# A change to a kernel

A Trainium2 kernel in raw Bass. Each change is traced through the code before it is run; then its result is given, and at the end why.

## The kernel

This version passes the check below.

~~~python
from contextlib import ExitStack
import concourse.bass as bass
from concourse import mybir
ALU = mybir.AluOpType
ACT = mybir.ActivationFunctionType
AX = mybir.AxisListType
F32 = mybir.dt.float32
BF16 = mybir.dt.bfloat16
U8 = mybir.dt.uint8
I32 = mybir.dt.int32
RMAX = bass.bass_isa.ReduceOp.max
P = 128
SLOPE = (0.2, 0.2, 0.01, 0.2)
ELU, NONE, RELU = "elu", "none", "relu"
OUTPUT = (ELU, ELU, NONE, RELU)
EPS = 1e-5
TINY = 1e-38
MAGIC = float(0x5F3759DF)
def build(nc, x, adj, ent, W0, a0, W1, a1, a2, a3, out):
    N, F = x.shape
    NB = N // P
    SB = 4
    NS = NB // SB
    CW = SB * P
    F1 = F + 1
    RING = 4
    CHUNK = 1024
    NCH = N // CHUNK
    LAYERS = 4
    ctx = ExitStack()
    with ctx:
        def sb(name, shape, dt):
            return ctx.enter_context(nc.sbuf_tensor(name, shape, dt))
        def ps(name):
            return ctx.enter_context(nc.psum_tensor(name, [P, 512], F32))
        def sem(name):
            return ctx.enter_context(nc.semaphore(name))
        h = [sb("h0", [P, NB, F1], F32), sb("h1", [P, NB, F1], F32)]
        agg = sb("agg", [P, NB, F1], F32)
        tmp = sb("tmp", [P, NB, F1], F32)
        identf = sb("identf", [P, P], F32)
        identb = sb("identb", [P, P], BF16)
        onesf = sb("onesf", [P, P], F32)
        picks = sb("picks", [65, P], BF16)
        wmat = sb("wmat", [F, 2, F], F32)
        acol = sb("acol", [F, LAYERS, 2], F32)
        arep = sb("arep", [F, P], F32)
        wt = sb("wt", [F, 2, F], F32)
        wrow = sb("wrow", [P, LAYERS, 2, F], F32)
        E = sb("E", [F1, 2, F1], F32)
        colsum = sb("colsum", [F1, P], F32)
        meanrow = sb("meanrow", [P, F1], F32)
        scol = sb("scol", [P, NB], F32)
        dcol = sb("dcol", [P, NB], F32)
        ycol = sb("ycol", [P, NB], F32)
        st = sb("st", [P, 8, NB], F32)
        ext = sb("ext", [P, 4], F32)
        exta = sb("exta", [P, 4], F32)
        drow = sb("drow", [P, N], F32)
        nat = sb("nat", [P, 2, SB, N], BF16)
        junk = sb("junk", [P, CHUNK], BF16)
        rmax = sb("rmax", [P, SB, NCH], F32)
        sm = sb("sm", [P, 8, SB], F32)
        diag = sb("diag", [P, 2, SB, P], F32)
        xrow = sb("xrow", [P, CW], F32)
        s2hi = sb("s2hi", [65, CW], BF16)
        s2r = sb("s2r", [65, CW], F32)
        s2mid = sb("s2mid", [65, CW], BF16)
        s2rows = sb("s2rows", [65, CW], BF16)
        U = sb("U", [P, RING, CW], F32)
        stg = sb("stg", [P, 2, NB, CW], U8)
        numT = sb("numT", [F1, CW], F32)
        Wp = [ps(f"Wp{i}") for i in range(RING)]
        acc = ps("acc")
        rowp = [ps("rowp0"), ps("rowp1")]
        natp = ps("natp")
        maskT = nc.dram_tensor("maskT", [NB, P, N], U8, kind="Internal").ap()
        loaded = sem("loaded")
        consts = sem("consts")
        setup_pe = sem("setup_pe")
        setup_dve = sem("setup_dve")
        setup_act = sem("setup_act")
        hready = sem("hready")
        stored = [sem("stored0"), sem("stored1")]
        out_ready = sem("out_ready")
        adj_v = adj.rearrange("(p b) j -> b p j", b=NB)
        nat_j = nat[:, :, :, :].rearrange("p h k (j b) -> p h k b j", b=NB)
        drow_b = drow[:, :].rearrange("p (j b) -> p b j", b=NB)
        x_v = x.rearrange("(p b) f -> p b f", b=NB)
        ent_v = ent.rearrange("(p b) f -> p b f", b=NB)
        out_v = out.rearrange("(p b) f -> p b f", b=NB)
        mask_v = maskT.rearrange("b p i -> p b i")
        L = []
        for l in range(LAYERS):
            L.append({n: sem(f"{n}_{l}") for n in (
                "ext_ready", "ext_all", "diag_d", "drow_mm", "drow_ok", "cs_mm", "cs_ok", "mr_mm", "mr_ok",
                "landed0", "landed1", "landed2", "landed3", "landed4", "landed5", "landed6", "landed7",
                "binned", "diag_ok", "rows_mm", "rows_ev", "res_ok", "rows_ok", "turned", "saved",
                "w_full", "u_full", "p_full", "acc_full", "numt_ok", "nat_mm", "agg_ok",
                "elu_in", "elu_out", "layer")})
        block = ctx.enter_context(nc.Block())
        def src(l):
            return 1 if l == 0 else (l + 1) % 2
        def res(l):
            return 0 if l == 0 else (l + 1) % 2
        def dst(l):
            return 0 if l == 0 else l % 2
        @block.sync
        def _(sp):
            sp.dma_start(h[0][:, :, 0:F], x_v).then_inc(loaded, 16)
            sp.dma_start(h[1][:, :, 0:F], ent_v).then_inc(loaded, 16)
            sp.dma_start(wmat[:, 0, :], W0).then_inc(loaded, 16)
            sp.dma_start(wmat[:, 1, :], W1).then_inc(loaded, 16)
            for l, a in enumerate((a0, a1, a2, a3)):
                for t in range(2):
                    sp.dma_start(acol[:, l, t:t + 1], a[F * t:F * t + F, :]).then_inc(loaded, 16)
            for half in range(2):
                sp.sem_inc(stored[half], 16)
            for l in range(LAYERS):
                S = L[l]
                with sp.Fori(0, N - 2 * CW + 1, 2 * CW) as i0:
                    for half in range(2):
                        sp.wait_ge(S["saved"], i0 + (half + 1) * CW)
                        sp.dma_start(mask_v[:, :, bass.ds(i0 + half * CW, CW)], stg[:, half]).then_inc(
                            stored[half], 16)
            sp.wait_ge(L[LAYERS - 1]["layer"], 1)
            sp.dma_start(out_v, h[dst(LAYERS - 1)][:, :, 0:F]).then_inc(out_ready, 16)
            sp.wait_ge(out_ready, 16)
            for half in range(2):
                sp.wait_ge(stored[half], 16 + 16 * NS // 2 * LAYERS)
        @block.gpsimd
        def _(pool):
            nc.gpsimd.memset(identf[:], 0.0).then_inc(consts, 1)
            pool.wait_ge(consts, 1)
            nc.gpsimd.affine_select(out=identf[:], in_=identf[:], compare_op=ALU.not_equal, fill=1.0, base=0,
                                    pattern=[[-1, P]], channel_multiplier=1).then_inc(consts, 1)
            for l in range(LAYERS):
                S = L[l]
                def load(s, half):
                    for k in range(SB):
                        pool.dma_start(nat[:, half, k, :], adj_v[s * SB + k]).then_inc(
                            S[f"landed{half * SB + k}"], 16)
                if l:
                    pool.wait_ge(L[l - 1]["layer"], 1)
                load(0, 0)
                pool.wait_ge(S["ext_ready"], 1)
                nc.gpsimd.partition_all_reduce(exta[:, 0:2], ext[:, 0:2], P, RMAX).then_inc(S["ext_all"], 1)
                with pool.Fori(0, NS // 2) as J:
                    pool.wait_ge(S["turned"], J * 2 * NB + NB)
                    load(J * 2 + 1, 1)
                    pool.wait_ge(S["turned"], J * 2 * NB + 2 * NB)
                    load((J * 2 + 2) % NS, 0)
        @block.tensor
        def _(pe):
            pe.wait_ge(setup_dve, 1)
            for m in range(2):
                nc.tensor.matmul(rowp[0][0:F, F * m:F * m + F], wmat[:, m, :], identf[0:F, 0:F],
                                 start=True, stop=True).then_inc(setup_pe, 1)
            for l in range(LAYERS):
                for t in range(2):
                    n = 2 * l + t
                    pe.wait_ge(setup_dve, 2 + n)
                    rhs = wt[:, l, :] if l < 2 else identf[0:F, 0:F]
                    nc.tensor.matmul(rowp[1][:, 0:F], arep[:, :], rhs, start=True, stop=True).then_inc(setup_pe, 1)
            for l in range(LAYERS):
                S = L[l]
                V = h[src(l)]
                e = E[:, 1 if l == 1 else 0, :]
                pe.wait_ge(hready, l + 1)
                pe.sem_inc(S["turned"], NB)
                for b in range(NB):
                    mm = nc.tensor.matmul(natp[0:F1, 0:P], V[:, b, :], onesf[:, :], start=(b == 0), stop=(b == NB - 1))
                mm.then_inc(S["cs_mm"], 1)
                pe.wait_ge(S["cs_ok"], 1)
                nc.tensor.matmul(natp[:, 0:F1], colsum[:, :], e, start=True, stop=True).then_inc(S["mr_mm"], 1)
                for c in range(N // CW):
                    pe.wait_ge(S["diag_d"], c + 1)
                    if c >= 2:
                        pe.wait_ge(S["drow_ok"], c - 1)
                    nc.tensor.matmul(rowp[c % 2][:, :], onesf[:, :], diag[:, c % 2], start=True, stop=True).then_inc(
                        S["drow_mm"], 1)
                with pe.Fori(0, NS // 2) as J:
                    for half in range(2):
                        s = J * 2 + half
                        pe.wait_ge(S["diag_ok"], s + 1)
                        for q in range(2):
                            mm = nc.tensor.matmul(rowp[q][:, :], onesf[:, :], diag[:, q], start=True, stop=True)
                        mm.then_inc(S["rows_mm"], 1)
                        pe.wait_ge(S["binned"], s * SB + SB)
                        for t in range(NB + 3):
                            if t < NB:
                                for k in range(SB):
                                    mm = nc.tensor.matmul(Wp[t % RING][:, P * k:P * k + P], nat_j[:, half, k, t, :],
                                                          identb[:, :], start=(k == 0), stop=True,
                                                          skip_group_check=True)
                                mm.then_inc(S["turned"], 1)
                            if 0 <= t - 1 < NB:
                                if t == 1:
                                    pe.wait_ge(S["rows_ok"], s + 1)
                                pe.wait_ge(S["saved"], (s * NB + t) * (CW // NB))
                                nc.tensor.matmul(Wp[(t - 1) % RING][:, :], picks[:, :], s2rows[:, :], start=False,
                                                 stop=True, skip_group_check=True).then_inc(S["w_full"], 1)
                            if 0 <= t - 3 < NB:
                                b = t - 3
                                pe.wait_ge(S["p_full"], s * NB + b + 1)
                                mm = nc.tensor.matmul(acc[0:F1, :], V[:, b, :], U[:, b % RING, :], start=(b == 0),
                                                      stop=(b == NB - 1))
                        mm.then_inc(S["acc_full"], 1)
                        pe.wait_ge(S["numt_ok"], s + 1)
                        for k in range(SB):
                            mm = nc.tensor.matmul(natp[:, F1 * k:F1 * k + F1], numT[:, P * k:P * k + P], e,
                                                  start=True, stop=True)
                        mm.then_inc(S["nat_mm"], 1)
        @block.scalar
        def _(act):
            for l in range(LAYERS):
                S = L[l]
                act.wait_ge(S["cs_mm"], 1)
                nc.scalar.activation(colsum[:, :], natp[0:F1, 0:P], ACT.Copy).then_inc(S["cs_ok"], 1)
                act.wait_ge(S["mr_mm"], 1)
                nc.scalar.activation(meanrow[:, :], natp[:, 0:F1], ACT.Copy).then_inc(S["mr_ok"], 1)
                for c in range(N // CW):
                    act.wait_ge(S["drow_mm"], c + 1)
                    nc.scalar.activation(drow_b[:, SB * c:SB * c + SB, :],
                                         rowp[c % 2][:, :].rearrange("p (b j) -> p b j", b=SB), ACT.Copy).then_inc(
                        S["drow_ok"], 1)
                with act.Fori(0, NS // 2) as J:
                    for half in range(2):
                        s = J * 2 + half
                        act.wait_ge(stored[half], 16 * NS // 2 * l + 16 * J + 16)
                        act.wait_ge(S["rows_mm"], s + 1)
                        nc.scalar.activation(s2hi[:, :], rowp[0][0:65, :], ACT.Copy).then_inc(S["rows_ev"], 1)
                        nc.scalar.activation(s2rows[0:1, :], rowp[0][0:1, :], ACT.Copy).then_inc(S["rows_ev"], 1)
                        nc.scalar.activation(xrow[:, :], rowp[1][:, :], ACT.Copy).then_inc(S["rows_ev"], 1)
                        for t in range(NB + 2):
                            if t < NB:
                                act.wait_ge(S["turned"], s * NB + t + 1 + NB)
                                nc.scalar.activation(stg[:, half, t, :], Wp[t % RING][:, :], ACT.Relu,
                                                     bias=1.0).then_inc(S["saved"], CW // NB)
                            if t >= 2:
                                b = t - 2
                                act.wait_ge(S["u_full"], s * NB + b + 1)
                                nc.scalar.activation(U[:, b % RING, :], U[:, b % RING, :], ACT.Exp,
                                                     bias=dcol[:, b:b + 1]).then_inc(S["p_full"], 1)
                        act.wait_ge(S["acc_full"], s + 1)
                        nc.scalar.activation(numT[:, :], acc[0:F1, :], ACT.Copy).then_inc(S["numt_ok"], 1)
                        act.wait_ge(S["nat_mm"], s + 1)
                        nc.scalar.activation(agg[:, bass.ts(s, SB), :],
                                             natp[:, 0:SB * F1].rearrange("p (k f) -> p k f", k=SB),
                                             ACT.Copy).then_inc(S["agg_ok"], 1)
                if OUTPUT[l] == ELU:
                    act.wait_ge(S["elu_in"], 1)
                    nc.scalar.activation(tmp[:, :, 0:F], tmp[:, :, 0:F], ACT.Exp).then_inc(S["elu_out"], 1)
        @block.vector
        def _(dve):
            v = nc.vector
            def then_drain(_):
                dve.drain()
            def rows_of(col, n):
                return col.unsqueeze(2).to_broadcast([P, n, F])
            def scores(l):
                for t, (node, col) in enumerate(((h[res(l)], scol), (h[src(l)], dcol))):
                    v.tensor_tensor(tmp[:, :, 0:F], node[:, :, 0:F],
                                    wrow[:, l, t, :].unsqueeze(1).to_broadcast([P, NB, F]), ALU.mult)
                    dve.drain()
                    v.tensor_reduce(col[:, :], tmp[:, :, 0:F], AX.X, ALU.add)
                    dve.drain()
                v.tensor_scalar(ycol[:, :], dcol[:, :], -(1.0 - SLOPE[l]), None, ALU.mult)
                v.tensor_reduce(ext[:, 0:1], dcol[:, :], AX.X, ALU.max)
                v.tensor_reduce(ext[:, 1:2], dcol[:, :], AX.X, ALU.min, negate=True)
                dve.drain().then_inc(L[l]["ext_ready"], 1)
            v.memset(onesf[:], 1.0)
            v.memset(picks[:], 0.0)
            v.memset(s2rows[:], 0.0)
            for b in range(2):
                v.memset(h[b][:, :, F:F1], 1.0)
            dve.drain()
            for r in (0, 32, 64):
                v.memset(picks[r:r + 1, :], 1.0)
            dve.wait_ge(consts, 2)
            v.tensor_copy(identb[:], identf[:])
            dve.wait_ge(loaded, 16 * 12)
            for m in range(2):
                v.tensor_copy(E[:, m, :], identf[0:F1, 0:F1])
            dve.drain()
            v.tensor_copy(E[0:F, 1, 0:F], wmat[:, 1, :])
            dve.drain().then_inc(setup_dve, 1)
            dve.wait_ge(setup_pe, 2)
            v.tensor_copy(wt[:, :, :], rowp[0][0:F, 0:2 * F].rearrange("p (m f) -> p m f", m=2))
            for l in range(LAYERS):
                for t in range(2):
                    n = 2 * l + t
                    v.tensor_scalar(arep[:, :], onesf[0:F, :], acol[:, l, t:t + 1], None, ALU.mult)
                    dve.drain().then_inc(setup_dve, 1)
                    dve.wait_ge(setup_pe, 3 + n)
                    v.tensor_copy(wrow[:, l, t, :], rowp[1][:, 0:F])
                    dve.drain()
            scores(0)
            dve.drain().then_inc(hready, 1)
            for l in range(LAYERS):
                S = L[l]
                slope = SLOPE[l]
                for c in range(NB // SB):
                    if c >= 2:
                        dve.wait_ge(S["drow_mm"], c - 1)
                    v.tensor_tensor(diag[:, c % 2], identf[:, :].unsqueeze(1).to_broadcast([P, SB, P]),
                                    dcol[:, SB * c:SB * c + SB].unsqueeze(2).to_broadcast([P, SB, P]),
                                    ALU.mult).then_inc(S["diag_d"], 1)
                dve.wait_ge(S["ext_all"], 1)
                v.tensor_tensor(ext[:, 2:3], exta[:, 0:1], exta[:, 1:2], ALU.add)
                dve.drain()
                v.tensor_scalar(ext[:, 3:4], ext[:, 2:3], -2.0, -256.0, ALU.mult, ALU.add)
                v.tensor_scalar(exta[:, 2:3], exta[:, 1:2], -1.0, None, ALU.mult)
                dve.drain()
                dve.wait_ge(S["drow_ok"], N // CW)
                dve.wait_ge(S["drow_mm"], N // CW)
                def binarise(half, k, turn):
                    dve.wait_ge(S[f"landed{half * SB + k}"], turn)
                    v.tensor_scalar(nat[:, half, k, :], nat[:, half, k, :], 0.0, ext[:, 3:4], ALU.is_le, ALU.mult)
                    dve.drain().then_inc(S["binned"], 1)
                def row_max(half, k, c):
                    dve.drain()
                    v.tensor_tensor_reduce(junk[:, :], nat[:, half, k, CHUNK * c:CHUNK * c + CHUNK],
                                           drow[:, CHUNK * c:CHUNK * c + CHUNK], 1.0, -3.0e38, ALU.add, ALU.max,
                                           rmax[:, k, c:c + 1])
                def row_terms(s):
                    dve.drain()
                    v.tensor_reduce(sm[:, 0, :], rmax[:, :, :], AX.X, ALU.max)
                    dve.drain()
                    v.tensor_scalar(sm[:, 1, :], sm[:, 0, :], exta[:, 2:3], None, ALU.max)
                    dve.drain()
                    sc = scol[:, bass.ts(s, SB)]
                    v.tensor_tensor(sm[:, 2, :], sm[:, 1, :], sc, ALU.add)
                    dve.drain()
                    v.scalar_tensor_tensor(out=sm[:, 3, :], in0=sm[:, 2, :], scalar=slope, in1=sm[:, 2, :],
                                           op0=ALU.mult, op1=ALU.max)
                    dve.drain()
                    v.scalar_tensor_tensor(out=sm[:, 4, :], in0=sc, scalar=slope, in1=sm[:, 3, :],
                                           op0=ALU.mult, op1=ALU.subtract)
                    v.tensor_scalar(sm[:, 5, :], sc, 1.0 - slope, None, ALU.mult)
                    dve.drain()
                    v.tensor_tensor(diag[:, :, :, :].rearrange("p q k j -> p (q k) j"),
                                    identf[:, :].unsqueeze(1).to_broadcast([P, 2 * SB, P]),
                                    sm[:, 4:6, :].rearrange("p q k -> p (q k)").unsqueeze(2).to_broadcast(
                                        [P, 2 * SB, P]), ALU.mult).then_inc(S["diag_ok"], 1)
                for k in range(SB):
                    binarise(0, k, 16)
                    for c in range(NCH):
                        row_max(0, k, c)
                row_terms(0)
                with dve.Fori(0, NS // 2) as J:
                    for half in range(2):
                        s = J * 2 + half
                        dve.wait_ge(S["rows_ev"], 3 * s + 3)
                        v.tensor_tensor(s2r[:, :], rowp[0][0:65, :], s2hi[:, :], ALU.subtract)
                        dve.drain()
                        v.tensor_copy(s2mid[:, :], s2r[:, :])
                        dve.drain()
                        v.tensor_copy(s2rows[32:33, :], s2mid[32:33, :])
                        v.tensor_tensor(s2rows[64:65, :], s2r[64:65, :], s2mid[64:65, :], ALU.subtract)
                        dve.drain().then_inc(S["rows_ok"], 1)
                        for t in range(NB):
                            dve.wait_ge(S["w_full"], s * NB + t + 1)
                            v.scalar_tensor_tensor(out=U[:, t % RING, :], in0=xrow[:, :], scalar=ycol[:, t:t + 1],
                                                   in1=Wp[t % RING][:, :], op0=ALU.max,
                                                   op1=ALU.add).then_inc(S["u_full"], 1)
                            if t % 8 == 0:
                                binarise(1 - half, t // 8, 16 * J + (16 if half == 0 else 32))
                            if t % 2 == 1:
                                row_max(1 - half, t // 8, t % 8 // 2)
                        row_terms((s + 1) % NS)
                dve.wait_ge(S["agg_ok"], NS)
                dve.wait_ge(S["mr_ok"], 1)
                den = agg[:, :, F:F1].rearrange("p b o -> p (b o)")
                v.tensor_scalar(st[:, 0, :], den, 0.0, None, ALU.is_le)
                dve.drain()
                v.tensor_tensor(tmp[:, :, :], st[:, 0, :].unsqueeze(2).to_broadcast([P, NB, F1]),
                                meanrow[:, :].unsqueeze(1).to_broadcast([P, NB, F1]), ALU.mult)
                dve.drain()
                v.tensor_tensor(agg[:, :, :], agg[:, :, :], tmp[:, :, :], ALU.add)
                dve.drain()
                v.reciprocal(st[:, 1, :], den)
                dve.drain()
                A = agg[:, :, 0:F]
                Z = tmp[:, :, 0:F]
                H = h[res(l)][:, :, 0:F]
                v.tensor_tensor(A, A, rows_of(st[:, 1, :], NB), ALU.mult)
                dve.drain()
                if l == 0:
                    v.tensor_tensor(A, A, H, ALU.add)
                    dve.drain()
                if OUTPUT[l] == ELU:
                    v.tensor_scalar(Z, A, 0.0, None, ALU.min)
                    dve.drain().then_inc(S["elu_in"], 1)
                    dve.wait_ge(S["elu_out"], 1)
                    v.scalar_tensor_tensor(out=A, in0=A, scalar=0.0, in1=Z, op0=ALU.max, op1=ALU.add)
                    dve.drain()
                    v.scalar_tensor_tensor(out=A, in0=A, scalar=-1.0, in1=H, op0=ALU.add, op1=ALU.add)
                elif OUTPUT[l] == RELU:
                    v.scalar_tensor_tensor(out=A, in0=A, scalar=0.0, in1=H, op0=ALU.max, op1=ALU.add)
                else:
                    v.tensor_tensor(A, A, H, ALU.add)
                dve.drain()
                v.tensor_reduce(st[:, 2, :], A, AX.X, ALU.add)
                dve.drain()
                v.tensor_scalar(st[:, 3, :], st[:, 2, :], 1.0 / F, None, ALU.mult)
                dve.drain()
                v.tensor_tensor(A, A, rows_of(st[:, 3, :], NB), ALU.subtract)
                dve.drain()
                v.tensor_tensor(Z, A, A, ALU.mult)
                dve.drain()
                v.tensor_reduce(st[:, 4, :], Z, AX.X, ALU.add)
                dve.drain()
                v.tensor_scalar(st[:, 5, :], st[:, 4, :], 1.0 / F, EPS, ALU.mult, ALU.add)
                dve.drain()
                v.tensor_scalar(st[:, 6, :].bitcast(I32), st[:, 5, :].bitcast(I32), 1, None,
                                ALU.logical_shift_right)
                dve.drain()
                v.tensor_scalar(st[:, 7, :].bitcast(I32), st[:, 6, :].bitcast(I32), -1.0, MAGIC, ALU.mult, ALU.add)
                dve.drain()
                for _ in range(4):
                    v.tensor_tensor(st[:, 6, :], st[:, 7, :], st[:, 7, :], ALU.mult)
                    dve.drain()
                    v.scalar_tensor_tensor(out=st[:, 6, :], in0=st[:, 6, :], scalar=-0.5, in1=st[:, 5, :],
                                           op0=ALU.mult, op1=ALU.mult)
                    dve.drain()
                    v.scalar_tensor_tensor(out=st[:, 7, :], in0=st[:, 6, :], scalar=1.5, in1=st[:, 7, :],
                                           op0=ALU.add, op1=ALU.mult)
                    dve.drain()
                v.tensor_tensor(h[dst(l)][:, :, 0:F], A, rows_of(st[:, 7, :], NB), ALU.mult)
                dve.drain().then_inc(S["layer"], 1)
                if l + 1 < LAYERS:
                    scores(l + 1)
                    dve.drain().then_inc(hready, 1)
_INS = ["x", "adj", "L0_gnn_entity_embs", "L0_gnn_W", "L0_gnn_a", "L1_gnn_W", "L1_gnn_a", "L2_gnn_a", "L3_gnn_a"]
def kernel(**inputs):
    import numpy as _np
    import concourse.bacc as _bacc
    from concourse import mybir as _mybir
    from concourse.bass_utils import run_bass_kernel_spmd as _run
    nc = _bacc.Bacc("TRN2", target_bir_lowering=False, num_devices=1)
    arrays, args = {}, []
    for name in _INS:
        a = _np.ascontiguousarray(inputs[name])
        arrays[f"in_{name}_dram"] = a
        args.append(nc.dram_tensor(f"in_{name}_dram", a.shape, _mybir.dt.from_np(a.dtype), kind="ExternalInput").ap())
    shape = inputs["x"].shape
    res = nc.dram_tensor("out_dram", shape, _mybir.dt.float32, kind="ExternalOutput").ap()
    build(nc, *args, res)
    r = _run(nc, [arrays], core_ids=[0])
    return r.results[0]["out_dram"]
~~~

## The check

Each version is built for the chip and then run in the instruction-level simulator with its race detector on. The run must end, and the outputs must be finite and agree with the reference within bounds. A version can fail by a data race, a semaphore race, a deadlock, NaN or inf, wrong values, a read of memory that it has not written, or a refusal by the build. The simulator fills memory that was never written with NaN and refuses most reads of bytes that still belong to an earlier tile. The race detector takes semaphore waits and drains, with what follows from them, as order. Queue order serves between TensorE's matmuls and transposes, except in the row-tile case below; on another engine it does not order a compute instruction's write after an earlier compute instruction's read, whatever the distance. It also counts as data races, when nothing orders them, two engines on one PSUM bank and 32-partition quadrant, reads included; two matmuls from different row tiles of one tiling mode into one bank and quadrant; and two Pool instructions in which different Q7 cores both read or both write the same 16 partitions, the cores being counted from each operand's start partition. A wait on an engine's compute instruction covers its earlier compute instructions. Most reads of SBUF or PSUM bytes last written under another tensor's name are refused, padding included.

## Change 1, to the kernel above

~~~diff
--- before.py
+++ after.py
@@ -14,6 +14,7 @@
 ELU, NONE, RELU = "elu", "none", "relu"
 OUTPUT = (ELU, ELU, NONE, RELU)
 EPS = 1e-5
+FAST_RANGE = 60.0
 TINY = 1e-38
 MAGIC = float(0x5F3759DF)
 def build(nc, x, adj, ent, W0, a0, W1, a1, a2, a3, out):
@@ -27,6 +28,10 @@
     CHUNK = 1024
     NCH = N // CHUNK
     LAYERS = 4
+    HALF = N // 2
+    TR = 4
+    MR = 8
+    HB = NB // 2
     ctx = ExitStack()
     with ctx:
         def sb(name, shape, dt):
@@ -70,18 +75,27 @@
         U = sb("U", [P, RING, CW], F32)
         stg = sb("stg", [P, 2, NB, CW], U8)
         numT = sb("numT", [F1, CW], F32)
+        numF = sb("numF", [P, HALF], F32)
+        choice = sb("choice", [P, 1], I32)
+        qcol = sb("qcol", [P, NB], F32)
+        wcol = sb("wcol", [P, NB], F32)
+        rcol = sb("rcol", [P, NB], F32)
+        VW = sb("VW", [P, NB, F], F32)
+        MT = sb("MT", [F, 2 * F], F32)
+        EF = sb("EF", [P, 2, F1], F32)
+        T = nat[:, 0].rearrange("p k j -> p (k j)").bitcast(F32).rearrange("p (t i) -> p t i", t=TR)
+        mring = stg[:, 0].rearrange("p b i -> p (b i)").rearrange("p (t i) -> p t i", i=HALF)
         Wp = [ps(f"Wp{i}") for i in range(RING)]
         acc = ps("acc")
         rowp = [ps("rowp0"), ps("rowp1")]
         natp = ps("natp")
-        maskT = nc.dram_tensor("maskT", [NB, P, N], U8, kind="Internal").ap()
+        maskT = nc.dram_tensor("maskT", [P, NB * N], U8, kind="Internal").ap()
         loaded = sem("loaded")
         consts = sem("consts")
         setup_pe = sem("setup_pe")
         setup_dve = sem("setup_dve")
         setup_act = sem("setup_act")
         hready = sem("hready")
-        stored = [sem("stored0"), sem("stored1")]
         out_ready = sem("out_ready")
         adj_v = adj.rearrange("(p b) j -> b p j", b=NB)
         nat_j = nat[:, :, :, :].rearrange("p h k (j b) -> p h k b j", b=NB)
@@ -89,15 +103,17 @@
         x_v = x.rearrange("(p b) f -> p b f", b=NB)
         ent_v = ent.rearrange("(p b) f -> p b f", b=NB)
         out_v = out.rearrange("(p b) f -> p b f", b=NB)
-        mask_v = maskT.rearrange("b p i -> p b i")
-        L = []
-        for l in range(LAYERS):
-            L.append({n: sem(f"{n}_{l}") for n in (
-                "ext_ready", "ext_all", "diag_d", "drow_mm", "drow_ok", "cs_mm", "cs_ok", "mr_mm", "mr_ok",
-                "landed0", "landed1", "landed2", "landed3", "landed4", "landed5", "landed6", "landed7",
-                "binned", "diag_ok", "rows_mm", "rows_ev", "res_ok", "rows_ok", "turned", "saved",
-                "w_full", "u_full", "p_full", "acc_full", "numt_ok", "nat_mm", "agg_ok",
-                "elu_in", "elu_out", "layer")})
+        mask_v = maskT.rearrange("p (b i) -> p b i", b=NB)
+        first_path_sem = sem("paths")
+        path = {n: sem(n) for n in (
+            "diag_d", "drow_mm", "drow_ok", "cs_mm", "cs_ok", "mr_mm", "mr_ok",
+            "landed0", "landed1", "landed2", "landed3", "landed4", "landed5", "landed6", "landed7",
+            "binned", "diag_ok", "rows_mm", "rows_ev", "rows_ok", "turned", "saved", "stored0", "stored1",
+            "w_full", "u_full", "p_full", "acc_full", "numt_ok", "nat_mm", "agg_ok",
+            "f_in", "f_exp", "f_vw", "f_diag", "f_rmm", "f_row", "f_t", "f_pv", "f_num",
+            "f_nat") + tuple(f"f_mask{i}" for i in range(MR))}
+        L = [path | {n: sem(f"{n}_{l}") for n in (
+            "ext_ready", "ext_all", "choice", "elu_in", "elu_out", "layer", "left", "go")} for l in range(LAYERS)]
         block = ctx.enter_context(nc.Block())
         def src(l):
             return 1 if l == 0 else (l + 1) % 2
@@ -105,6 +121,17 @@
             return 0 if l == 0 else (l + 1) % 2
         def dst(l):
             return 0 if l == 0 else l % 2
+        def branch(eng, l, general, fast):
+            if l == 0:
+                general(l)
+                return
+            eng.wait_ge(L[l]["choice"], 1)
+            eng.wait_ge(L[l - 1]["go"], 1)
+            narrow = eng.value_load(choice[0:1, 0:1], min_val=0, max_val=1)
+            with eng.If(narrow):
+                fast(l)
+            with eng.Else():
+                general(l)
         @block.sync
         def _(sp):
             sp.dma_start(h[0][:, :, 0:F], x_v).then_inc(loaded, 16)
@@ -114,42 +141,66 @@
             for l, a in enumerate((a0, a1, a2, a3)):
                 for t in range(2):
                     sp.dma_start(acol[:, l, t:t + 1], a[F * t:F * t + F, :]).then_inc(loaded, 16)
-            for half in range(2):
-                sp.sem_inc(stored[half], 16)
-            for l in range(LAYERS):
-                S = L[l]
+            def general(l):
+                S = L[l]
+                for half in range(2):
+                    sp.sem_inc(S[f"stored{half}"], 16)
                 with sp.Fori(0, N - 2 * CW + 1, 2 * CW) as i0:
                     for half in range(2):
                         sp.wait_ge(S["saved"], i0 + (half + 1) * CW)
                         sp.dma_start(mask_v[:, :, bass.ds(i0 + half * CW, CW)], stg[:, half]).then_inc(
-                            stored[half], 16)
+                            S[f"stored{half}"], 16)
+                for half in range(2):
+                    sp.wait_ge(S[f"stored{half}"], 16 + 16 * NS // 2)
+            def fast(l):
+                S = L[l]
+                for half in range(2):
+                    with sp.Fori(0, NB * N - MR * N + 1, MR * N) as at:
+                        for u in range(MR):
+                            first = sp.compute_val(at + (u * N + HALF * half))
+                            sp.wait_ge(S["f_t"], at // N + half * NB + u + 1)
+                            sp.dma_start(mring[:, u], maskT[:, bass.ds(first, HALF)]).then_inc(
+                                S[f"f_mask{u}"], 16)
+            for l in range(LAYERS):
+                S = L[l]
+                branch(sp, l, general, fast)
+                sp.wait_ge(S["left"], 4)
+                for n in path.values():
+                    sp.sem_clear(n)
+                sp.drain().then_inc(S["go"], 1)
             sp.wait_ge(L[LAYERS - 1]["layer"], 1)
             sp.dma_start(out_v, h[dst(LAYERS - 1)][:, :, 0:F]).then_inc(out_ready, 16)
             sp.wait_ge(out_ready, 16)
-            for half in range(2):
-                sp.wait_ge(stored[half], 16 + 16 * NS // 2 * LAYERS)
         @block.gpsimd
         def _(pool):
             nc.gpsimd.memset(identf[:], 0.0).then_inc(consts, 1)
             pool.wait_ge(consts, 1)
             nc.gpsimd.affine_select(out=identf[:], in_=identf[:], compare_op=ALU.not_equal, fill=1.0, base=0,
                                     pattern=[[-1, P]], channel_multiplier=1).then_inc(consts, 1)
-            for l in range(LAYERS):
+            def general(l):
                 S = L[l]
                 def load(s, half):
                     for k in range(SB):
                         pool.dma_start(nat[:, half, k, :], adj_v[s * SB + k]).then_inc(
                             S[f"landed{half * SB + k}"], 16)
-                if l:
-                    pool.wait_ge(L[l - 1]["layer"], 1)
                 load(0, 0)
-                pool.wait_ge(S["ext_ready"], 1)
-                nc.gpsimd.partition_all_reduce(exta[:, 0:2], ext[:, 0:2], P, RMAX).then_inc(S["ext_all"], 1)
                 with pool.Fori(0, NS // 2) as J:
                     pool.wait_ge(S["turned"], J * 2 * NB + NB)
                     load(J * 2 + 1, 1)
                     pool.wait_ge(S["turned"], J * 2 * NB + 2 * NB)
                     load((J * 2 + 2) % NS, 0)
+            def fast(l):
+                S = L[l]
+                pool.wait_ge(S["f_exp"], 2)
+                nc.gpsimd.tensor_tensor(VW[:, :, 0:F - 1], h[src(l)][:, :, 0:F - 1],
+                                        wcol[:, :].unsqueeze(2).to_broadcast([P, NB, F - 1]),
+                                        ALU.mult).then_inc(S["f_vw"], 1)
+            for l in range(LAYERS):
+                S = L[l]
+                pool.wait_ge(S["ext_ready"], 1)
+                nc.gpsimd.partition_all_reduce(exta[:, 0:2], ext[:, 0:2], P, RMAX).then_inc(S["ext_all"], 1)
+                branch(pool, l, general, fast)
+                pool.drain().then_inc(S["left"], 1)
         @block.tensor
         def _(pe):
             pe.wait_ge(setup_dve, 1)
@@ -162,17 +213,70 @@
                     pe.wait_ge(setup_dve, 2 + n)
                     rhs = wt[:, l, :] if l < 2 else identf[0:F, 0:F]
                     nc.tensor.matmul(rowp[1][:, 0:F], arep[:, :], rhs, start=True, stop=True).then_inc(setup_pe, 1)
-            for l in range(LAYERS):
+            pe.wait_ge(setup_dve, 2 + 2 * LAYERS)
+            for m in range(2):
+                nc.tensor.matmul(rowp[0][:, F * m:F * m + F], MT[:, :], wmat[:, 1, :] if m else identf[0:F, 0:F],
+                                 start=True, stop=True).then_inc(setup_pe, 1)
+            def colsums(l):
                 S = L[l]
                 V = h[src(l)]
                 e = E[:, 1 if l == 1 else 0, :]
-                pe.wait_ge(hready, l + 1)
-                pe.sem_inc(S["turned"], NB)
                 for b in range(NB):
                     mm = nc.tensor.matmul(natp[0:F1, 0:P], V[:, b, :], onesf[:, :], start=(b == 0), stop=(b == NB - 1))
                 mm.then_inc(S["cs_mm"], 1)
                 pe.wait_ge(S["cs_ok"], 1)
                 nc.tensor.matmul(natp[:, 0:F1], colsum[:, :], e, start=True, stop=True).then_inc(S["mr_mm"], 1)
+            def fast(l):
+                S = L[l]
+                e = 1 if l == 1 else 0
+                def rows(c):
+                    pe.wait_ge(S["f_diag"], c + 1)
+                    if c >= 2:
+                        pe.wait_ge(S["f_row"], c - 1)
+                    nc.tensor.matmul(rowp[c % 2][:, :], onesf[:, :], diag[:, c % 2], start=True,
+                                     stop=True).then_inc(S["f_rmm"], 1)
+                def tile(half, b):
+                    n = half * NB + b
+                    pe.wait_ge(S["f_t"], MR + n + 1)
+                    for c in range(SB):
+                        a = F * (c % 2)
+                        mm = nc.tensor.matmul(Wp[2 * half + c // 2][a:a + F, :], VW[:, b, :],
+                                              T[:, n % TR, CW * c:CW * c + CW], start=(b == 0), stop=(b == NB - 1))
+                    mm.then_inc(S["f_pv"], 1)
+                def natural(half):
+                    pe.wait_ge(S["f_num"], 2 * half + 2)
+                    for c in range(SB):
+                        if c >= 2 or half:
+                            pe.wait_ge(S["f_nat"], SB * half + c - 1)
+                        a = F * (c % 2)
+                        for k in range(SB):
+                            at = CW * (c // 2) + P * k
+                            mm = nc.tensor.matmul((natp, acc)[c % 2][:, F1 * k:F1 * k + F1],
+                                                  numF[a:a + F, at:at + P], EF[a:a + F, e, :], start=True, stop=True)
+                        mm.then_inc(S["nat_mm"], 1)
+                for c in range(4):
+                    rows(c)
+                pe.wait_ge(S["f_vw"], 2)
+                pe.sem_inc(S["f_pv"], TR)
+                for b in range(NB):
+                    tile(0, b)
+                    if b == 8:
+                        for c in range(4, 8):
+                            rows(c)
+                    if b == 12:
+                        colsums(l)
+                for b in range(NB):
+                    tile(1, b)
+                    if b == 4:
+                        pe.wait_ge(S["mr_ok"], 1)
+                        natural(0)
+                natural(1)
+            def general(l):
+                S = L[l]
+                V = h[src(l)]
+                e = E[:, 1 if l == 1 else 0, :]
+                pe.sem_inc(S["turned"], NB)
+                colsums(l)
                 for c in range(N // CW):
                     pe.wait_ge(S["diag_d"], c + 1)
                     if c >= 2:
@@ -211,14 +315,49 @@
                             mm = nc.tensor.matmul(natp[:, F1 * k:F1 * k + F1], numT[:, P * k:P * k + P], e,
                                                   start=True, stop=True)
                         mm.then_inc(S["nat_mm"], 1)
+            for l in range(LAYERS):
+                pe.wait_ge(hready, l + 1)
+                branch(pe, l, general, fast)
+                pe.drain().then_inc(L[l]["left"], 1)
         @block.scalar
         def _(act):
-            for l in range(LAYERS):
+            def colsums(l):
                 S = L[l]
                 act.wait_ge(S["cs_mm"], 1)
                 nc.scalar.activation(colsum[:, :], natp[0:F1, 0:P], ACT.Copy).then_inc(S["cs_ok"], 1)
                 act.wait_ge(S["mr_mm"], 1)
                 nc.scalar.activation(meanrow[:, :], natp[:, 0:F1], ACT.Copy).then_inc(S["mr_ok"], 1)
+            def fast(l):
+                S = L[l]
+                act.wait_ge(S["f_in"], 1)
+                nc.scalar.activation(qcol[:, :], st[:, 0, :], ACT.Exp, scale=1.0 - SLOPE[l]).then_inc(S["f_exp"], 1)
+                nc.scalar.activation(wcol[:, :], st[:, 0, :], ACT.Exp, scale=SLOPE[l]).then_inc(S["f_exp"], 1)
+                nc.scalar.activation(rcol[:, :], st[:, 1, :], ACT.Exp, scale=SLOPE[l] - 1.0).then_inc(S["f_exp"], 1)
+                act.wait_ge(S["f_exp"], 2)
+                nc.scalar.activation(VW[:, :, F - 1:F], wcol[:, :].unsqueeze(2), ACT.Copy).then_inc(S["f_vw"], 1)
+                def rows(c):
+                    act.wait_ge(S["f_rmm"], c + 1)
+                    nc.scalar.activation(drow[:, CW * c:CW * c + CW], rowp[c % 2][:, :], ACT.Copy).then_inc(
+                        S["f_row"], 1)
+                for c in range(8):
+                    rows(c)
+                colsums(l)
+                for half in range(2):
+                    act.wait_ge(S["f_pv"], TR + NB * (half + 1))
+                    for b in range(2):
+                        nc.scalar.activation(numF[:, CW * b:CW * b + CW], Wp[2 * half + b][:, :],
+                                             ACT.Copy).then_inc(S["f_num"], 1)
+                    for c in range(SB):
+                        act.wait_ge(S["nat_mm"], SB * half + c + 1)
+                        s0 = SB * (SB * half + c)
+                        nc.scalar.activation(agg[:, s0:s0 + SB, :], (natp, acc)[c % 2][:, 0:SB * F1].rearrange(
+                            "p (k f) -> p k f", k=SB), ACT.Copy).then_inc(S["f_nat"], 1)
+                        if c == SB - 1:
+                            act.wait_ge(S["f_nat"], SB * half + SB)
+                act.sem_inc(S["agg_ok"], NS)
+            def general(l):
+                S = L[l]
+                colsums(l)
                 for c in range(N // CW):
                     act.wait_ge(S["drow_mm"], c + 1)
                     nc.scalar.activation(drow_b[:, SB * c:SB * c + SB, :],
@@ -227,7 +366,7 @@
                 with act.Fori(0, NS // 2) as J:
                     for half in range(2):
                         s = J * 2 + half
-                        act.wait_ge(stored[half], 16 * NS // 2 * l + 16 * J + 16)
+                        act.wait_ge(S[f"stored{half}"], 16 * J + 16)
                         act.wait_ge(S["rows_mm"], s + 1)
                         nc.scalar.activation(s2hi[:, :], rowp[0][0:65, :], ACT.Copy).then_inc(S["rows_ev"], 1)
                         nc.scalar.activation(s2rows[0:1, :], rowp[0][0:1, :], ACT.Copy).then_inc(S["rows_ev"], 1)
@@ -248,6 +387,10 @@
                         nc.scalar.activation(agg[:, bass.ts(s, SB), :],
                                              natp[:, 0:SB * F1].rearrange("p (k f) -> p k f", k=SB),
                                              ACT.Copy).then_inc(S["agg_ok"], 1)
+            for l in range(LAYERS):
+                S = L[l]
+                branch(act, l, general, fast)
+                act.drain().then_inc(S["left"], 1)
                 if OUTPUT[l] == ELU:
                     act.wait_ge(S["elu_in"], 1)
                     nc.scalar.activation(tmp[:, :, 0:F], tmp[:, :, 0:F], ACT.Exp).then_inc(S["elu_out"], 1)
@@ -295,9 +438,59 @@
                     dve.wait_ge(setup_pe, 3 + n)
                     v.tensor_copy(wrow[:, l, t, :], rowp[1][:, 0:F])
                     dve.drain()
+            last = identf[0:F, F - 1:F]
+            for q in range(2):
+                v.tensor_scalar(MT[:, F * q:F * q + F - 1], identf[0:F, 0:F - 1], last, None, ALU.subtract)
+                v.memset(MT[:, F * q + F - 1:F * q + F], 0.0)
+            dve.drain().then_inc(setup_dve, 1)
+            dve.wait_ge(setup_pe, 2 + 2 * LAYERS + 2)
+            v.tensor_copy(EF[:, :, 0:F], rowp[0][:, 0:2 * F].rearrange("p (m f) -> p m f", m=2))
+            for m in range(2):
+                v.tensor_tensor(EF[:, m, F:F1], identf[:, F - 1:F], identf[:, P - 1:P], ALU.add)
             scores(0)
             dve.drain().then_inc(hready, 1)
-            for l in range(LAYERS):
+            def bounds(l):
+                S = L[l]
+                dve.wait_ge(S["ext_all"], 1)
+                v.tensor_tensor(ext[:, 2:3], exta[:, 0:1], exta[:, 1:2], ALU.add)
+                dve.drain()
+                if l:
+                    v.tensor_scalar(choice[:, :], ext[:, 2:3], FAST_RANGE, None, ALU.is_le)
+                    dve.drain().then_inc(S["choice"], 1)
+            def fast(l):
+                S = L[l]
+                v.tensor_scalar(st[:, 0, :], dcol[:, :], exta[:, 0:1], None, ALU.subtract)
+                v.tensor_scalar(st[:, 1, :], scol[:, :], exta[:, 0:1], 0.0, ALU.add, ALU.max)
+                dve.drain().then_inc(S["f_in"], 1)
+                dve.wait_ge(S["f_exp"], 3)
+                def rows(c):
+                    if c >= 2:
+                        dve.wait_ge(S["f_rmm"], c - 1)
+                    v.tensor_tensor(diag[:, c % 2], identf[:, :].unsqueeze(1).to_broadcast([P, SB, P]),
+                                    rcol[:, SB * c:SB * c + SB].unsqueeze(2).to_broadcast([P, SB, P]),
+                                    ALU.mult).then_inc(S["f_diag"], 1)
+                def tiles(half):
+                    with dve.Fori(0, NB // MR) as g:
+                        for u in range(MR):
+                            n = half * NB + u
+                            dve.wait_ge(S[f"f_mask{u}"], g * 16 + 16 * (half * (NB // MR) + 1))
+                            dve.wait_ge(S["f_pv"], g * MR + n + 1)
+                            v.scalar_tensor_tensor(
+                                out=T[:, u % TR, :], in0=drow[:, HALF * half:HALF * half + HALF],
+                                scalar=qcol[:, bass.ds(g * MR + u, 1)], in1=mring[:, u, :],
+                                op0=ALU.max, op1=ALU.mult).then_inc(S["f_t"], 1)
+                dve.sem_inc(S["f_t"], MR)
+                for c in range(4):
+                    rows(c)
+                for c in range(4, 6):
+                    rows(c)
+                dve.wait_ge(S["f_row"], 4)
+                tiles(0)
+                for c in range(6, 8):
+                    rows(c)
+                dve.wait_ge(S["f_row"], 8)
+                tiles(1)
+            def general(l):
                 S = L[l]
                 slope = SLOPE[l]
                 for c in range(NB // SB):
@@ -306,9 +499,6 @@
                     v.tensor_tensor(diag[:, c % 2], identf[:, :].unsqueeze(1).to_broadcast([P, SB, P]),
                                     dcol[:, SB * c:SB * c + SB].unsqueeze(2).to_broadcast([P, SB, P]),
                                     ALU.mult).then_inc(S["diag_d"], 1)
-                dve.wait_ge(S["ext_all"], 1)
-                v.tensor_tensor(ext[:, 2:3], exta[:, 0:1], exta[:, 1:2], ALU.add)
-                dve.drain()
                 v.tensor_scalar(ext[:, 3:4], ext[:, 2:3], -2.0, -256.0, ALU.mult, ALU.add)
                 v.tensor_scalar(exta[:, 2:3], exta[:, 1:2], -1.0, None, ALU.mult)
                 dve.drain()
@@ -369,8 +559,13 @@
                             if t % 2 == 1:
                                 row_max(1 - half, t // 8, t % 8 // 2)
                         row_terms((s + 1) % NS)
+            for l in range(LAYERS):
+                S = L[l]
+                bounds(l)
+                branch(dve, l, general, fast)
                 dve.wait_ge(S["agg_ok"], NS)
                 dve.wait_ge(S["mr_ok"], 1)
+                dve.drain().then_inc(S["left"], 1)
                 den = agg[:, :, F:F1].rearrange("p b o -> p (b o)")
                 v.tensor_scalar(st[:, 0, :], den, 0.0, None, ALU.is_le)
                 dve.drain()
~~~

### Trace

1. The diff, hunk by hunk.
 - Constants: `FAST_RANGE`, `HALF`, `TR=4`, `MR=8`, `HB`.
 - Buffers: `numF`, `choice`, `qcol`, `wcol`, `rcol`, `VW`, `MT`, `EF`. `T` is a view of `nat[:, 0]` and `mring` a view of `stg[:, 0]`. `maskT` becomes `[P, NB*N]`.
 - Semaphores: one shared `path` set, and eight per layer, among them `choice`, `left`, `go`.
 - `branch`: layer 0 runs `general`; later layers load `choice` and run `fast` or `general`.
 - Sync: `stored` per layer, mask loads in `fast`, clears of the `path` set between layers.
 - Pool: reduction before the branch; `fast` multiplies into `VW`.
 - PE: setup matmuls for `EF`; `fast` with `rows`, `tile`, `natural`; `colsums` split out.
 - ACT: `fast` with three exps, eight `rows`, `numF` and `agg` copies.
 - DVE: `MT`/`EF` setup, `bounds`, `fast` with `rows` and `tiles`, `left` after the branch.

2. Sizes. `t // 8` as an index over SB=4 gives NB=32, hence N=4096; F is 64, as the row pairs 63/127 suit. `T` needs 4 x 2048 x 4 = 32768 bytes, and `nat[:, 0]` has 4 x 4096 x 2 = 32768. `mring` is 8 x 2048 = 16384 bytes, and `stg[:, 0]` is 32 x 512 = 16384. The growth is about 17.8 KB on about 180 KB, below the roughly 208 KiB that the Trainium skill (SBUF) gives as usable. Semaphores: 49 shared, 8 per layer (32 over the four layers) and 8 others, under the 256 on the core, of which some are reserved.

3. Setup counts. `setup_dve` is 1 after `E`, 9 after eight `arep`, 10 after `MT`; PE waits for `2 + 2 * LAYERS` = 10. `setup_pe` is 2 + 8 + 2 = 12, which is what DVE waits for. `EF` is whole before `hready`, since `scores(0)` drains first. These close.

4. Algebra of the fast path. `T` is max(r_i, q_j) times mask, weighted by w_j, which is proportional per row to exp of the leaky relu. Feature 63 is replaced by w, and `MT` gives X[m] - X[63], valid because the layer outputs have zero feature sum. The clamp of `st[:, 1]` at 0 gives r=1 with q at most 1, so the row is only rescaled. No value fault shows.

5. Can the clears race? `sp.wait_ge(S["left"], 4)` needs drains of Pool, PE, ACT and DVE. Landed loads: half 0 gets 5 x 16 = 80 and the last `binarise` waits for 16*3+32 = 80; half 1 gets 64 and the last wait is 64. `stored` is waited for by sync itself. Engines touch `path` again only after `go`. This closes where the later layers take `fast`.

6. Layer 0 through `general`. `turned` starts with NB from PE, `stored` with 16 from sync; ACT waits for `16 * J + 16` on each half; `bounds(0)` keeps `ext[:, 2:3]` and its drain before `ext[:, 3:4]`. Every count is that of one layer. Layer 0 ends, `left` reaches 4, `go` rises.

7. Which branch at layer 1? `choice` is 1 where max d - min d is at most 60. The rows of `h` are normalised over 64 features, so each has norm about 8 and a score is at most 8 times the norm of half of `a`. With ordinary weights the spread is far under 60, so `fast` is to be expected. The draw itself is not printed.

8. Start of `fast`. DVE drains into `f_in`; ACT raises `f_exp` to 3; Pool waits for 2 and ACT itself for 2 before its `VW` column; PE waits for `f_vw` 2, which needs both. DVE `rows`: c=0,1 free; c=2..5 wait for `f_rmm` 1, 2, 3, 4. PE does `rows(0..3)`, with c=2,3 waiting for `f_row` 1, 2 from ACT. All reached. DVE has raised `f_diag` to 6, then passes `dve.wait_ge(S["f_row"], 4)` and enters `tiles(0)`.

9. Mask ring. DVE adds MR=8 to `f_t`; the load of tile n waits for n+1, so tile 0..7 go at once, and tile 8 waits for 9, which tile 0's op gives. DVE waits for 16 on `f_mask0`, then 32 on its second turn. One semaphore per slot. The loads run ahead properly.

10. T ring against PE. `pe.sem_inc(S["f_pv"], TR)` gives 4. DVE waits for `g * MR + n + 1`: tile 0 needs 1, tile 3 needs 4, tile 4 needs 5, supplied by PE's tile 0. PE's `tile(0, b)` waits for `MR + n + 1`, that is 9 for b=0, met once DVE's tile 0 ends. The rings advance together up to b=8.

11. Does PE's work at b=8 get its inputs? After `tile(0, b)` with b=8 the code is:
 `for c in range(4, 8): rows(c)`
 `rows(4)` waits for `f_diag` 5 and `rows(5)` for 6; both are there, with `f_row` 3 and 4 satisfied. `rows(6)` waits at `pe.wait_ge(S["f_diag"], c + 1)` for 7.

12. Who raises `f_diag` to 7? Only DVE's `for c in range(6, 8): rows(c)`, which stands after `tiles(0)`. `tiles(0)` covers 32 tiles in `dve.Fori(0, NB // MR)` with no `rows` inside. So DVE must finish tile 31 first, with `f_pv` at least 32.

13. What has PE given by then? `f_pv` = 4 + 9 = 13 after tiles 0..8. DVE may run tile 12 (needs 13). Tile 13 is g=1, u=5: it needs `1 * 8 + 5 + 1` = 14. PE raises 14 only with `tile(0, 9)`, which follows `rows(6)` on its queue. DVE waits for PE's tile 9, PE waits for DVE's diag 6. The cycle holds on every schedule.

14. Could another engine break it? ACT waits in its own `rows(6)` for `f_rmm` 7, which PE gives after the blocked matmul. Sync waits for `f_t` 22 before the load of tile 21, DVE having reached 8 + 13 = 21. Pool has drained into `left`. Nobody else increments `f_diag` or `f_pv`. Two `diag` slots also hold only c=4 and c=5, so the DVE order is not merely a matter of counts.

15. Faults met earlier? `VW` columns 0..62 (Pool) and 63 (ACT) are disjoint; `rowp` evacuation is guarded by `f_row`; the `Wp` halves use all 128 contraction rows and differ in column tile, so no row tiles meet in one bank. `diag` reuse by DVE waits on `f_rmm`. `natural` uses row tiles 0 and 64 in `natp` and `acc`, separate banks, and lies beyond the block. No race before the stop was found.

16. Weighing. The cycle between `rows(6)` on PE after tile 8 and tile 13 on DVE is certain once `fast` is entered, and it comes in the first fast layer. The only escape from this cycle is a draw that makes every layer choose `general`, which the normalised rows make unlikely. The forecast is a hang at layer 1, with PE waiting for `f_diag` 7 and DVE for `f_pv` 14.

Verdict before the run: it deadlocks (chance of passing: 4 in 100).

### Result

The version deadlocked.

~~~text
DeadlockException: Deadlock detected!
simulate(): machine quiescent with 16 timeline(s) still parked — deadlock:
  core 0 I-11991: parked on SemWait { wait: SyncWait { sync_type: semaphore, id: 146, ant_name: Some("f_pv"), wait_mode: sem_ge_reg, wait_value: None, wait_reg: Some("DVE_tmp_9261") }, receive_overhead_ns: 11 }
  core 0 I-187: parked on SemWait { wait: SyncWait { sync_type: semaphore, id: 145, ant_name: Some("f_t"), wait_mode: sem_ge_reg, wait_value: None, wait_reg: Some("SP_tmp_184") }, receive_overhead_ns: 0 }
  core 0 I-2104: parked on SemWait { wait: SyncWait { sync_type: semaphore, id: 142, ant_name: Some("f_diag"), wait_mode: sem_ge_imm, wait_value: Some(7), wait_reg: None }, receive_overhead_ns: 12 }
  core 0 I-6568: parked on SemWait { wait: SyncWait { sync_type: semaphore, id: 143, ant_name: Some("f_rmm"), wait_mode: sem_ge_imm, wait_value: Some(7), wait_reg: None }, receive_overhead_ns: 8 }
[cut]
~~~

## Trying a fix

Steps 12 and 13 found it: `f_diag` 7 is PE's wait, `f_rmm` 7 is ACT's; the register values for `f_pv` and `f_t` are unprinted. PE must finish half 0 before `rows(6)`. `colsums`, which ACT serves after its eight rows, must follow too.

~~~diff
--- before.py
+++ after.py
@@ -261,9 +261,7 @@
                 for b in range(NB):
                     tile(0, b)
-                    if b == 8:
-                        for c in range(4, 8):
-                            rows(c)
-                    if b == 12:
-                        colsums(l)
+                for c in range(4, 8):
+                    rows(c)
+                colsums(l)
                 for b in range(NB):
                     tile(1, b)
~~~

PE now gives all 36 counts of `f_pv` without another diagonal, so DVE ends `tiles(0)` and supplies `rows(6)` and `rows(7)`. ACT then serves `colsums` before copying half 0, and `mr_ok` still precedes `natural(0)`. No count or buffer changes. The later stages of `fast`, with 64-row tiles into `natp` and `acc`, and the clears after it run for the first time; their counts close on paper, but a hidden race there remains the risk. Chance of passing: 83 in 100.

The patched version passed the check.

The run confirms that the cycle is gone; the patched version was not run on a chip. "PE must finish half 0 before `rows(6)`" is too strong: tile 31 needs `f_pv` 32, which `tile(0, 27)` already gives. The patch cures the fault, but gives up the overlap of `rows(4)` to `rows(7)` and `colsums` with half 0 on PE. With PE's block left at b=8, DVE's diags 6 and 7 could instead go inside `tiles(0)`, after tile 8 and before tile 13 (not run). Between its groups of eight they would deadlock again: after tile 7, diag 6 would wait for `f_rmm` 5, which PE gives only past tile 8, and after tile 15 it comes too late.

## Why change 1 failed

The rule comes from the code: a `T` ring of four lets DVE run at most four tiles ahead of PE, so a diag that PE needs at b=8 cannot sit behind tile 31. Before the change, the diags for `drow` (`diag_d`) were all issued ahead of the tile loop on DVE, and their matmuls ahead of it on PE. A chip would hang too (not run): the waits cannot be met on any schedule.

The trace in hindsight. Steps 12 and 13 decided it, and these hold, as does step 14's sync wait for `f_t` 22 against 21. One sentence in step 7 is false for layer 1: there `wrow` is built with `wt[:, l, :]`, so a score is at most 8 times the norm of W1 times half of `a`, not of half of `a` alone. The forecast does not turn on it.

Step 7 rested on inputs that are not printed; the parked `f_` semaphores settle that a layer did take `fast`. That it was layer 1 is likely, but the message does not name it. The patched version bears out the algebra of step 4 and the bank and race checks of step 15 within the check's bounds, as far as that version entered `fast`.

To carry over. When a side job is interleaved into a ring pipeline at different points on two engines, compute how far the ring lets the producer run ahead. Check that the side job's producer step lies before that point on its queue, and, where that step itself waits for the consumer, that it does not stand ahead of the tiles which the consumer needs to reach that count.
